# A change to a kernel

A Trainium2 kernel in Tile. Each change is traced through the code before it is run; then its result is given, and at the end why.

## The inputs

From the reference program:

~~~python
kernel_name = 'mk_conv_seq_d4_conv_nchw128_f8d26d'
~~~

The reference program's inputs, by name, type and shape:

~~~text
x: float32 [2, 128, 64, 64]
L0_conv_gn_w: float32 [128]
L0_conv_gn_b: float32 [128]
L0_conv_w_qkv: float32 [384, 128]
L0_conv_b_qkv: float32 [384]
L0_conv_w_proj: float32 [128, 128]
L0_conv_b_proj: float32 [128]
L1_conv_cv1_w: float32 [64, 128, 3, 3]
L1_conv_cv1_g: float32 [64]
L1_conv_cv1_b: float32 [64]
L1_conv_conv0_w: float32 [128, 64, 9, 9]
L1_conv_conv0_g: float32 [128]
L1_conv_conv0_b: float32 [128]
L1_conv_offx_w: float32 [18, 64, 3, 3]
L1_conv_offx_b: float32 [18]
L1_conv_offx_g: float32 [18]
L1_conv_offx_beta: float32 [18]
L1_conv_dscx_w: float32 [128, 64, 9]
L1_conv_dscx_b: float32 [128]
L1_conv_gnx_g: float32 [128]
L1_conv_gnx_b: float32 [128]
L1_conv_offy_w: float32 [18, 64, 3, 3]
L1_conv_offy_b: float32 [18]
L1_conv_offy_g: float32 [18]
L1_conv_offy_beta: float32 [18]
L1_conv_dscy_w: float32 [128, 64, 9]
L1_conv_dscy_b: float32 [128]
L1_conv_gny_g: float32 [128]
L1_conv_gny_b: float32 [128]
L1_conv_fuse_w: float32 [128, 384, 1, 1]
L1_conv_fuse_g: float32 [128]
L1_conv_fuse_b: float32 [128]
L2_conv_w1: float32 [128, 128, 3, 3]
L2_conv_b1: float32 [128]
L2_conv_w2: float32 [128, 128, 3, 3]
L2_conv_b2: float32 [128]
L3_conv_ln_w: float32 [128]
L3_conv_ln_b: float32 [128]
L3_conv_W_in: float32 [512, 128]
L3_conv_conv_w: float32 [256, 1, 4]
L3_conv_conv_b: float32 [256]
L3_conv_W_xp: float32 [40, 256]
L3_conv_W_dt: float32 [256, 8]
L3_conv_b_dt: float32 [256]
L3_conv_A_log: float32 [256, 16]
L3_conv_Dp: float32 [256]
L3_conv_W_out: float32 [128, 256]
L3_conv_W_fuse: float32 [128, 512]
L3_conv_b_fuse: float32 [128]
~~~

## The kernel

This version passes the check below. Parts that the changes do not touch are left out, as marked.

~~~python
from contextlib import ExitStack
import numpy as np
import concourse.bass as bass
import concourse.tile as tile
from concourse import mybir
from concourse.masks import make_identity
from concourse._compat import with_exitstack
F32 = mybir.dt.float32
F16 = mybir.dt.float16
BF16 = mybir.dt.bfloat16
F32R = mybir.dt.float32r
I32 = mybir.dt.int32
AF = mybir.ActivationFunctionType
ALU = mybir.AluOpType
AX = mybir.AxisListType
PSUM = bass.MemoryType.PSUM
P = 128
NB = 2
HW = 64
L = HW * HW
BLK = 512
NBLK = L // BLK
RB = BLK // HW
NH = 4
CH = P // NH
K9 = 9
KC = K9 // 2
HP = HW + 2
H8 = HW + 2 * KC
N_STATE = 16
DTR = 8
VEC = [
# ... lines 33 to 39 left out
VI = {n: i for i, n in enumerate(VEC)}
class Ctx:
    pass
def interior(g, b, r0=0, rows=HW):
    return g.xa[:, b, 1 + r0 : 1 + r0 + rows, 1 : 1 + HW]
def columns(g, b, w0, n):
    return g.xa[:, b, 1 : 1 + HW, 1 + w0 : 1 + w0 + n].rearrange("p h w -> p w h")
def img(t):
    return t.rearrange("p (r w) -> p r w", w=HW)
def vec(g, name):
    i = VI[name]
    return g.vecs[:, i : i + 1]
def group_affine(g, sm, ps_tile, mv, grp, gamma, beta, eps, unbias):
    nc = g.nc
    nc.tensor.matmul(ps_tile[:, 0:1], grp, mv[:, 0:1], start=True, stop=True)
    mg = sm.tile([P, 1], F32, name="ga_mg")
    nc.vector.tensor_copy(mg, ps_tile[:, 0:1])
    dm = sm.tile([P, 1], F32, name="ga_dm")
    nc.vector.tensor_sub(dm, mv[:, 0:1], mg)
    vt = sm.tile([P, 1], F32, name="ga_vt")
    nc.vector.scalar_tensor_tensor(vt, dm, dm, mv[:, 1:2], ALU.mult, ALU.add)
    nc.tensor.matmul(ps_tile[:, 1:2], grp, vt, start=True, stop=True)
    sd = sm.tile([P, 1], F32, name="ga_sd")
    nc.scalar.activation(sd, ps_tile[:, 1:2], AF.Sqrt, bias=eps, scale=unbias)
    rs = sm.tile([P, 1], F32, name="ga_rs")
    nc.vector.reciprocal(rs, sd)
    sc = sm.tile([P, 1], F32, name="ga_sc")
    nc.vector.tensor_mul(sc, rs, gamma)
    tm = sm.tile([P, 1], F32, name="ga_tm")
    nc.vector.tensor_mul(tm, mg, sc)
    sh = sm.tile([P, 1], F32, name="ga_sh")
    nc.vector.tensor_sub(sh, beta, tm)
    return sc, sh
def flat(ap):
    return ap.rearrange("p r w -> p (r w)")
def layer0(g, I):
    nc, tc = g.nc, g.tc
    with ExitStack() as ctx:
        w = ctx.enter_context(tc.tile_pool(name="l0w", bufs=1))
        dr = ctx.enter_context(tc.tile_pool(name="l0dr", bufs=1, space=bass.MemoryType.DRAM))
        wv = w.tile([P, P], F32, name="wv")
        nc.scalar.dma_start(wv, I["wvT"])
        wpt = w.tile([P, P], F32, name="wpt")
        nc.scalar.dma_start(wpt, I["wprojT"])
        wp3 = w.tile([96, NH, P], F32, name="wp3")
        nc.scalar.dma_start(wp3, I["wproj3"])
        flag = w.tile([1, 1], I32, name="flag")
        bo = w.tile([P, 1], F32, name="bo")
        q4 = [w.tile([P, L], F32, name=f"q4{i}") for i in range(2)]
        k4 = [w.tile([P, L // BLK, P], F32, name=f"k4{i}") for i in range(2)]
        qd = [dr.tile([P, L], F32, name=f"qd{b}") for b in range(NB)]
        kd = [dr.tile([P, L], F32, name=f"kd{b}") for b in range(NB)]
        v3 = [w.tile([P, L // P, NH, P], BF16, name=f"v3{b}") for b in range(NB)]
        with ExitStack() as pctx:
            pw = pctx.enter_context(tc.tile_pool(name="l0pw", bufs=1))
            sm = pctx.enter_context(tc.tile_pool(name="l0psm", bufs=2))
            cp = pctx.enter_context(tc.tile_pool(name="l0cp", bufs=3))
            psq = pctx.enter_context(tc.tile_pool(name="l0psq", bufs=3, space=PSUM))
            psg = pctx.enter_context(tc.tile_pool(name="l0psg", bufs=2, space=PSUM))
            wqk = pw.tile([P, 4, P], F32, name="wqk")
            nc.scalar.dma_start(wqk, I["wqkT"])
            grp = pw.tile([P, P], F32, name="grp")
            nc.scalar.dma_start(grp, I["grp_mod"])
            hsel = pw.tile([P, NH], F32, name="hsel")
            nc.scalar.dma_start(hsel, I["hsel"])
            top = pw.tile([P, NB, 2, NBLK], F32, name="top")
            cs = pw.tile([P, NBLK, 2, BLK], F32, name="cs")
            for k in range(NBLK):
                nc.scalar.dma_start(cs[:, k], I["cossin"][:, :, k * BLK : (k + 1) * BLK])
            bv = pw.tile([P, 1], F32, name="bv")
            nc.scalar.dma_start(bv, I["bv"].unsqueeze(1))
            pb = psg.tile([P, BLK], F32, name="pm")
# ... lines 112 to 115 left out
            def group_norm(b):
                st = sm.tile([P, NBLK, 6], F32, name="st")
                for k in range(NBLK):
                    nc.vector.bn_stats(st[:, k, :], interior(g, b, k * RB, RB).rearrange("p r w -> p r w"))
                mv = sm.tile([P, 2], F32, name="mv")
                nc.vector.bn_aggr(mv, st.rearrange("p k s -> p (k s)"))
                pg = psg.tile([P, BLK], F32, name="pm")
                n = float(P // 4 * L)
                sc, sh = group_affine(g, sm, pg, mv, grp, vec(g, "gn_w"), vec(g, "gn_b"), g.eps6, n / (n - 1.0))
                for k in range(NBLK):
                    xv = interior(g, b, k * RB, RB)
                    nc.scalar.activation(xv, xv, AF.Identity, bias=sh, scale=sc)
            def rotated(b, k, j):
                n1 = ("bq", "bk")[j]
                pq = psq.tile([P, 2, BLK], F32, name="pq")
                for i in range(2):
                    nc.tensor.matmul(pq[:, i, :], wqk[:, 2 * j + i, :], interior(g, b, k * RB, RB), start=True, stop=True)
                t1 = sm.tile([P, BLK], F32, name="rt1")
                nc.vector.scalar_tensor_tensor(t1, pq[:, 0, :], vec(g, n1), cs[:, k, 0, :], ALU.add, ALU.mult)
                t2 = sm.tile([P, BLK], F32, name="rt2")
                nc.vector.scalar_tensor_tensor(t2, pq[:, 1, :], vec(g, n1 + "s"), cs[:, k, 1, :], ALU.add, ALU.mult)
                t3 = cp.tile([P, BLK], F32, name="rt3")
# ... lines 138 to 142 left out
            def values(b, k):
                pv = psg.tile([P, BLK], F32, name="pm")
# ... lines 145 to 150 left out
                v32 = sm.tile([P, 4, NH, CH], F32, name="v32")
# ... lines 152 to 173 left out
            t4 = pw.tile([P, NB, 2], F32, name="t4")
            nc.vector.tensor_reduce(t4, top, AX.X, ALU.max)
            nc.vector.tensor_mul(t4, t4, t4)
            pn = psg.tile([P, BLK], F32, name="pm")
# ... lines 178 to 181 left out
            hn = pw.tile([1, NB, 2, NH], F32, name="hn")
            nc.vector.tensor_copy(hn.rearrange("p b j h -> p (b j h)"), pn[0:1, : NB * 2 * NH])
            pr = pw.tile([1, NB, NH], F32, name="pr")
            nc.vector.tensor_mul(pr, hn[:, :, 0, :], hn[:, :, 1, :])
            ok = pw.tile([1, NB, NH], F32, name="ok")
            nc.vector.tensor_scalar(ok, pr, 81.0, None, ALU.is_lt)
            okm = pw.tile([1, 1], F32, name="okm")
# ... lines 189 to 195 left out
def load_head(g, qd, kd, q4, k4, n):
    b, h = divmod(n, NH)
    rows = slice(h * CH, (h + 1) * CH)
    src = kd[b][rows, :].rearrange("p (j r m) -> p j r m", r=4, m=P)
    for r in range(4):
        g.nc.sync.dma_start(k4[n % 2][r * CH : (r + 1) * CH], src[:, :, r, :])
        g.nc.sync.dma_start(q4[n % 2][r * CH : (r + 1) * CH, :], qd[b][rows, :])
def attend(g, v3, wpt, bo, qd, kd, q4, k4):
    nc, tc = g.nc, g.tc
    NS = L // P
    GR = 2
    with ExitStack() as ctx:
        ap = ctx.enter_context(tc.tile_pool(name="l0ap", bufs=1))
        sm = ctx.enter_context(tc.tile_pool(name="l0asm", bufs=2))
        ep = ctx.enter_context(tc.tile_pool(name="l0ep", bufs=8))
        pss = ctx.enter_context(tc.tile_pool(name="l0pss", bufs=3, space=PSUM))
        psa = ctx.enter_context(tc.tile_pool(name="l0psa", bufs=2, space=PSUM))
        att = {}
        def scores(group):
            ps = pss.tile([P, GR, BLK], F32, name="ps")
            for i, (b, h, qb, kb) in enumerate(group):
                rows = slice((kb % 4) * CH, (kb % 4 + 1) * CH)
                nc.tensor.matmul(
                    ps[:, i, :], k4[h % 2][rows, kb // 4, :], q4[h % 2][rows, qb * BLK : (qb + 1) * BLK],
                    start=True, stop=True,
                )
            e = ep.tile([P, GR, BLK], F16, name="e16")
            n = len(group)
            nc.scalar.activation(e[:, :n, :], ps[:, :n, :], AF.Exp)
            return e
        acc = None
        def weigh(group, e):
            nonlocal acc
            for i, (b, h, qb, kb) in enumerate(group):
                if kb == 0:
                    acc = psa.tile([P, BLK], F32, name="acc")
                nc.tensor.matmul(acc, v3[b][:, kb, h, :], e[:, i, :], start=(kb == 0), stop=(kb == NS - 1))
                if kb == NS - 1:
                    normalise(b, h, qb, acc)
                    if h == NH - 1:
                        done.append((b, qb))
        def normalise(b, h, qb, acc):
            if qb == h == 0:
                att[b] = ap.tile([P, L], F32, name="att")
            rec = sm.tile([96, BLK], F32, name="rec")
# ... lines 241 to 243 left out
            parts = sm.tile([CH, 3, BLK], F32, name="parts")
# ... lines 245 to 251 left out
        def project(b, qb):
            pp = pss.tile([P, GR, BLK], F32, name="ps")
            nc.tensor.matmul(pp[:, 0, :], wpt, att[b][:, qb * BLK : (qb + 1) * BLK], start=True, stop=True)
            xv = interior(g, b, qb * RB, RB)
            nc.vector.scalar_tensor_tensor(xv, img(pp[:, 0, :]), bo, xv, ALU.add, ALU.add)
# ... lines 257 to 259 left out
        held, done = [], []
# ... lines 261 to 275 left out
def attend_any(g, v3, wp3, bo, qd, kd, q4):
    nc, tc = g.nc, g.tc
    NS = L // P
    with ExitStack() as ctx:
        big = ctx.enter_context(tc.tile_pool(name="l0big", bufs=1))
        sm = ctx.enter_context(tc.tile_pool(name="l0sm", bufs=2))
        at = ctx.enter_context(tc.tile_pool(name="l0at", bufs=2))
        pss = ctx.enter_context(tc.tile_pool(name="l0ps2", bufs=2, space=PSUM))
        pst = ctx.enter_context(tc.tile_pool(name="l0pst", bufs=2, space=PSUM))
        pso = ctx.enter_context(tc.tile_pool(name="l0pso", bufs=1, space=PSUM))
        id16 = big.tile([P, P], F16, name="id16")
        nc.vector.tensor_copy(id16, g.ident)
        for b in range(NB):
# ... lines 289 to 291 left out
            def scores(qt, h):
                rows = slice(h * CH, (h + 1) * CH)
                s16 = at.tile([P, L], F16, name="s16")
                mx = sm.tile([P, 4], F32, name="mx")
                for j in range(4):
                    ps = pss.tile([P, 2, BLK], F32, name="ps")
# ... lines 298 to 311 left out
                nm16 = sm.tile([P, 1], F16, name="nm16")
                with nc.allow_low_precision("the reference's softmax is in float16"):
                    nc.vector.tensor_reduce(nm16, mx, AX.X, ALU.max, negate=True)
                nm = sm.tile([P, 1], F32, name="nm")
                nc.vector.tensor_scalar(nm, nm16, 8.0, None, ALU.add)
                e16 = at.tile([P, L], F16, name="e16s")
                return s16, nm, e16
            for qt in range(NS):
                aT = sm.tile([96, NH, P], F32, name="aT")
                for h in range(NH):
                    s16, nm, e16 = scores(qt, h)
                    nc.scalar.activation(e16, s16, AF.Exp, bias=nm)
                    pt = at.tile([P, NS, P], F16, name="pt")
                    for j in range(4):
                        pp = pst.tile([P, 8, P], F16, name="pp")
# ... lines 327 to 330 left out
                    po = pso.tile([P, P], F32, name="po")
                    for s in range(NS):
                        nc.tensor.matmul(po, v3[b][:, s, h, :], pt[:, s, :], start=(s == 0), stop=(s == NS - 1))
                    rec = sm.tile([96, P], F32, name="recs")
# ... lines 335 to 337 left out
                pp = pso.tile([P, P], F32, name="pm")
# ... lines 339 to 342 left out
def layer1(g, I):
    nc, tc = g.nc, g.tc
    with ExitStack() as ctx:
        big = ctx.enter_context(tc.tile_pool(name="l1big", bufs=1))
        hz = big.tile([P, H8, H8], F32, name="hz")
        fw = big.tile([P, 3, P], F32, name="fw")
        nc.scalar.dma_start(fw, I["fuseT"])
        stem_and_wide(g, I, hz, fw)
        pp = ctx.enter_context(tc.tile_pool(name="l1p", bufs=1))
        grp = pp.tile([P, P], F32, name="grp1")
        nc.scalar.dma_start(grp, I["grp_div"])
        dsc = pp.tile([P, 2, P], F32, name="dsc")
        dsw = pp.tile([P, 2, KC, P], F32, name="dsw")
# ... lines 356 to 359 left out
        dr = ctx.enter_context(tc.tile_pool(name="l1dr", bufs=1, space=bass.MemoryType.DRAM))
        pos = dr.tile([64, L], F32, name="pos")
# ... lines 362 to 364 left out
def stem_and_wide(g, I, hz, fw):
    nc, tc = g.nc, g.tc
    RP = 16
    NP = HW // 2
    NQ = K9 // 3
    CW = (H8 - 2) // 2
    with ExitStack() as ctx:
        a = ctx.enter_context(tc.tile_pool(name="l1a", bufs=1))
        wk = ctx.enter_context(tc.tile_pool(name="l1awk", bufs=2))
        ps = ctx.enter_context(tc.tile_pool(name="l1ps", bufs=8, space=PSUM))
        cw = a.tile([P, 9, 64], F32, name="cw")
        nc.sync.dma_start(cw, I["cv1T"])
        w0 = a.tile([P, K9, NQ, 3, P], F32, name="w0")
# ... lines 378 to 385 left out
        w1 = a.tile([P, K9, NQ, P], F32, name="w1")
        comb = [a.tile([P, 2, HW, CW], F32, name=f"comb{i}") for i in range(3)]
# ... lines 388 to 390 left out
        def wide_weights(t0):
            g0, g1, g2 = (w0[:, t0 : t0 + 3, :, x, :] for x in range(3))
            u = w1[:, t0 : t0 + 3]
            nc.vector.tensor_add(u, g0, g2)
            nc.vector.tensor_add(u, u, g1)
            nc.vector.tensor_scalar(u, u, 0.5, None, ALU.mult)
            nc.vector.tensor_sub(g1, u, g1)
        def stem(k):
            r0 = k * RB
            pc = ps.tile([P, BLK], F32, name="m")
# ... lines 401 to 419 left out
        def product(m, x, b, k):
            half = slice(64 * b, 64 * b + 64)
            for dy in sorted(range(K9), key=lambda d: abs(d - KC)):
                i0, i1 = max(0, KC - dy - k * RP), min(RP, HW + KC - dy - k * RP)
                for q in range(NQ):
                    x0 = 3 * q + (x > 0)
                    r0 = k * RP + i0 + dy - KC
                    src = comb[(0, 1, 2, 0)[x]][half, x0 % 2, r0 : r0 + i1 - i0, x0 // 2 : x0 // 2 + NP]
                    w = w1[half, dy, q, :] if x == 1 else w0[half, dy, q, (0, 0, 1, 2)[x], :]
                    yield lambda m=m, w=w, src=src, i0=i0, i1=i1, f=(dy == KC and q == 0), l=(dy == 2 * KC and q == NQ - 1): (
                        nc.tensor.matmul(m[:, i0 * NP : i1 * NP], w, src, start=f, stop=l)
                    )
        def fuse(k, o):
            for b in range(NB):
                for h in range(2):
                    pf = ps.tile([P, BLK], F32, name="m")
                    nc.tensor.matmul(pf, fw[:, 0, :], flat(o[b][:, h * RB : (h + 1) * RB, :]), start=True, stop=True)
                    xv = interior(g, b, k * RP + h * RB, RB)
                    if h:
                        nc.scalar.copy(xv, img(pf))
                    else:
                        nc.vector.tensor_copy(xv, img(pf))
        with tc.manual_schedule():
# ... lines 443 to 447 left out
            for k in range(HW // RP):
                m, y, o = {}, {}, {}
                for n, x in enumerate((1, 2, 0, 3)):
                    for b in range(NB):
                        m[x, b] = ps.tile([P, BLK], F32, name="m")
# ... lines 453 to 455 left out
                    for b in range(NB):
                        if x == 1:
                            m1 = wk.tile([P, BLK], F32, name=f"m1{b}", bufs=1)
                            nc.scalar.copy(m1, m[1, b])
                            y[b] = [wk.tile([P, BLK], F32, name=f"y{i}{b}") for i in range(2)]
# ... lines 461 to 464 left out
                        else:
# ... lines 466 to 468 left out
                            if x == 0:
                                o[b] = wk.tile([P, RP, HW], F32, name=f"o{b}", bufs=1)
# ... lines 471 to 478 left out
def offsets(g, I, hz, pos):
    nc, tc = g.nc, g.tc
    with ExitStack() as ctx:
        a = ctx.enter_context(tc.tile_pool(name="l1o", bufs=1))
        sm = ctx.enter_context(tc.tile_pool(name="l1osm", bufs=2))
        ps = ctx.enter_context(tc.tile_pool(name="l1ops", bufs=2, space=PSUM))
        ow = a.tile([P, 9, 64], F32, name="ow")
        nc.scalar.dma_start(ow, I["offT"])
        ov = a.tile([P, 3], F32, name="ov")
        cmat = a.tile([P, 64], F32, name="cmat")
        grid = a.tile([P, NBLK // 2, BLK], F32, name="grid")
# ... lines 490 to 494 left out
        ob = a.tile([P, 1], F32, name="ob")
        nc.vector.scalar_tensor_tensor(ob, ov[:, 0:1], ov[:, 1:2], ov[:, 2:3], ALU.mult, ALU.add)
        yt = a.tile([64, L], F32, name="yt")
        def conv(k):
            pc = ps.tile([P, BLK], F32, name="pc")
            for t in range(9):
                dy, dx = divmod(t, 3)
                x0 = KC - 1 + dx
                for e in range(2):
                    y0 = (k + e) * RB + KC - 1 + dy
                    nc.tensor.matmul(
                        pc[64 * e : 64 * e + 64, :], ow[:, t, :], hz[:, y0 : y0 + RB, x0 : x0 + HW],
                        start=(t == 0), stop=(t == 8),
                    )
            return pc
        def place(k, pc):
            th = sm.tile([P, BLK], F32, name="th")
            nc.scalar.activation(th, pc, AF.Tanh, bias=ob, scale=ov[:, 0:1])
            pu = ps.tile([P, BLK], F32, name="pu")
# ... lines 514 to 516 left out
            y0 = sm.tile([P, BLK], F32, name="y0")
# ... lines 518 to 537 left out
def snakes(g, ctx, hz, pos, dsc, dsw, grp, fw):
    nc, tc = g.nc, g.tc
    CN = 4
    NT = KC
    FAR = KC + 1
    NCH = (HW + NT - 1 + CN - 1) // CN
    RING = 16
    sm = ctx.enter_context(tc.tile_pool(name="l1sm", bufs=2))
    om = ctx.enter_context(tc.tile_pool(name="l1om", bufs=3))
    bp = ctx.enter_context(tc.tile_pool(name="l1b", bufs=1))
    wk = ctx.enter_context(tc.tile_pool(name="l1wk", bufs=4))
    psb = ctx.enter_context(tc.tile_pool(name="l1psb", bufs=2, space=PSUM))
    psf = ctx.enter_context(tc.tile_pool(name="l1psf", bufs=4, space=PSUM))
    psa = ctx.enter_context(tc.tile_pool(name="l1psa", bufs=1, space=PSUM))
    lines = bp.tile([P, RING // CN, CN, 64], F32, name="lines")
    feat = bp.tile([P, NB, RING, NT, HW], F32, name="feat")
    oraw = bp.tile([P, NB, L], F32, name="oraw")
    hats = {}
    later = []
    sf = sm.tile([P, NB, NBLK, 6], F32, name="st2", bufs=1)
    def transposed(di, n):
        if di > 1 or n >= HW // CN:
            return
        pt = psb.tile([P, BLK], F32, name="pb")
        v = pt[:, : CN * 64].rearrange("p (i c) -> p i c", c=64)
        for i in range(CN):
            u = n * CN + i + KC
            for b in range(NB):
                half = slice(64 * b, 64 * b + 64)
                line = hz[half, KC : KC + HW, u] if di == 0 else hz[half, u, KC : KC + HW]
                nc.tensor.matmul(v[half, i, :], line, g.ident[half, half], start=True, stop=True)
        nc.scalar.mul(lines[:, n % (RING // CN)], v, -1.0)
    def positions(di, m):
        if di > 1:
            return
        hats[di, m] = wk.tile([P, 2, NT, CN, HW], F32, name="hats")
        for b in range(NB):
            for x in range(2):
                o = (32 * di + 9 * b + FAR * x) * L + m * CN * HW
                src = pos.rearrange("r x -> (r x)")[o : o + NT * (L - HW)].rearrange("(t x) -> t x", x=L - HW)
                nc.sync.dma_start(
                    hats[di, m][64 * b : 64 * b + 64, x].rearrange("p t i h -> p t (i h)"),
                    src[:, : CN * HW].partition_broadcast(64),
                )
    def hat(di, m):
        if di < 2:
            v = hats[di, m].rearrange("p x t i h -> p (x t i h)")
            nc.scalar.activation(v, v, AF.Abs, bias=vec(g, "npixel"))
            nc.vector.tensor_scalar(v, v, 1.0, 0.0, ALU.subtract, ALU.min)
    def sample(di, m, i):
        pf = [psf.tile([P, 2, NT, HW], F32, name="pf") for b in range(NB)]
# ... lines 589 to 615 left out
    def convolve(di, j, st):
        acc = [psa.tile([P, RB, HW], F32, name=f"acd{b}") for b in range(NB)]
# ... lines 618 to 642 left out
    def affine(di, st):
        mv = sm.tile([P, NB, 2], F32, name="mv1")
# ... lines 645 to 647 left out
        pg = psb.tile([P, BLK], F32, name="pb")
        nc.tensor.matmul(pg[:, 0:NB], grp, mv[:, :, 0], start=True, stop=True)
        t = [sm.tile([P, NB], F32, name=f"af{i}") for i in range(5)]
# ... lines 651 to 662 left out
    def share(di, b, j, c):
        v = {}
        def silu():
            v["o"] = om.tile([P, BLK], F32, name="osil2")
            src = oraw[:, b, j * BLK : (j + 1) * BLK]
            nc.scalar.activation(v["o"], src, AF.Silu, bias=c[1][:, b : b + 1], scale=c[0][:, b : b + 1])
            v["p"] = psb.tile([P, BLK], F32, name="pb")
            nc.tensor.matmul(v["p"], fw[:, 1 + di, :], v["o"], start=True, stop=True)
        def add():
            v["f"] = columns(g, b, j * RB, RB) if di == 0 else interior(g, b, j * RB, RB)
            nc.vector.tensor_add(v["f"], v["f"], img(v["p"]))
            if di == 1:
                nc.scalar.activation(v["f"], v["f"], AF.Silu, bias=vec(g, "fuse_b"), scale=vec(g, "fuse_g"))
        def stats():
            if di == 1:
                nc.vector.bn_stats(sf[:, b, j, :], v["f"].rearrange("p r w -> p r w"))
                if j == NBLK - 1:
                    gate_stats(g, sm, b, sf[:, b])
        return silu, add, stats
    def in_turn(blocks):
        turns = []
        for n in range(len(blocks) + 2):
            turns.append([blocks[n - k][k] for k in range(3) if 0 <= n - k < len(blocks)])
        return turns
    with tc.manual_schedule():
# ... lines 688 to 692 left out
        for n in range(2 * NCH):
            di, m = divmod(n, NCH)
            if m == 0:
                st = sm.tile([P, NB, NBLK, 6], F32, name="st1")
# ... lines 697 to 705 left out
            if n == NCH:
                c = affine(0, st0)
                later = in_turn([share(0, b, j, c) for j in range(NBLK) for b in range(NB)])
            for _ in range(3):
                if later:
                    for f in later.pop(0):
                        f()
        c = affine(1, st)
        later = in_turn([share(1, b, j, c) for b in range(NB) for j in range(NBLK)])
        for fs in later:
            for f in fs:
                f()
def gate_stats(g, sm, b, st):
    nc = g.nc
    mv = sm.tile([P, 2], F32, name="mv2")
    nc.vector.bn_aggr(mv, st.rearrange("p k s -> p (k s)"))
    nc.vector.tensor_scalar(g.stat[:, b, 0:1], mv[:, 0:1], -1.0, None, ALU.mult)
    den = sm.tile([P, 1], F32, name="den")
    nc.vector.tensor_scalar(den, mv[:, 1:2], 4.0 * L / (L - 1.0), 4.0e-4, ALU.mult, ALU.add)
    nc.vector.reciprocal(g.stat[:, b, 1:2], den)
def gate(g, b, r0, rows, e, xr, eng):
    nc = g.nc
    nc.sync.dma_start(xr, g.xs[b][:, r0 * HW : (r0 + rows) * HW])
    fu = interior(g, b, r0, rows)
    nc.scalar.activation(img(e), fu, AF.Square, bias=g.stat[:, b, 0:1])
    nc.scalar.activation(e, e, AF.Sigmoid, bias=g.half, scale=g.stat[:, b, 1:2])
    nc.vector.tensor_mul(img(e), img(e), fu)
    eng.tensor_add(fu, img(xr), img(e))
def pair_weights(g, I, pool, stage):
    nc = g.nc
    g.pw = []
    for n, scale in ((1, 1.0), (2, 1.0 / 3.0)):
        raw = stage.tile([P, 3, 3, P], F32, name=f"raw{n}")
        nc.scalar.dma_start(raw.rearrange("p y x o -> p (y x) o"), I[f"w{n}T"])
        u = pool.tile([P, 3, 4, P], F32, name=f"u{n}")
# ... lines 741 to 747 left out
def layer2(g, I):
    nc, tc = g.nc, g.tc
    RP = 16
    NP = HW // 2
    with ExitStack() as ctx:
        a = ctx.enter_context(tc.tile_pool(name="l2a", bufs=1))
        wk = ctx.enter_context(tc.tile_pool(name="l2wk", bufs=2))
        ps = ctx.enter_context(tc.tile_pool(name="l2ps", bufs=8, space=PSUM))
        b23 = a.tile([P, 1], F32, name="b23")
        nc.vector.tensor_scalar(b23, vec(g, "b2"), 1.0 / 3.0, None, ALU.mult)
        v = [[a.tile([P, 4, HP, NP], F32, name=f"v{j}{b}") for b in range(NB)] for j in range(2)]
# ... lines 759 to 762 left out
        mid = [a.tile([P, RP, HP], F32, name=f"mid{i}") for i in range(2)]
# ... lines 764 to 766 left out
        def combine(dst, k, src):
            o = dst[:, :, 1 + k * RP : 1 + (k + 1) * RP, :]
            d = [src[:, :, i : i + 2 * NP - 1 : 2] for i in range(4)]
            nc.vector.tensor_add(o[:, 1], d[1], d[2])
            nc.vector.tensor_sub(o[:, 2], d[2], d[1])
            nc.gpsimd.tensor_sub(o[:, 0], d[0], d[2])
            nc.gpsimd.tensor_sub(o[:, 3], d[1], d[3])
        def gated(b, k):
            if g.gates:
                t = v[1][1][:, k, 1:65, :].rearrange("p r i -> p (r i)")
                gate(g, b, k * RP, RP, t[:, :1024], t[:, 1024:], nc.gpsimd if b else nc.vector)
        def image_rows(b, k):
            return g.xa[:, b, 1 + k * RP : 1 + (k + 1) * RP, :]
        def block(step, j, b, k):
            m = {}
            for x in (1, 2, 0, 3):
                m[x] = ps.tile([P, BLK], F32, name="m")
# ... lines 784 to 789 left out
            m1 = wk.tile([P, BLK], F32, name="m1")
            nc.scalar.activation(m1, m[1], AF.Identity, bias=vec(g, "b1") if j == 0 else b23)
            y = [wk.tile([P, BLK], F32, name=f"y{i}") for i in range(2)]
# ... lines 793 to 812 left out
        NK = HW // RP
# ... lines 814 to 825 left out
def layer3(g, I, out):
    nc, tc = g.nc, g.tc
    NJ = 4
    ND = 3
    NNG = N_STATE // NJ
    HB = 3
    with ExitStack() as ctx:
        a = ctx.enter_context(tc.tile_pool(name="l3a", bufs=1))
        dr = ctx.enter_context(tc.tile_pool(name="l3dr", bufs=2, space=bass.MemoryType.DRAM))
        psd = ctx.enter_context(tc.tile_pool(name="l3psd", bufs=3, space=PSUM))
        psb = ctx.enter_context(tc.tile_pool(name="l3psb", bufs=2, space=PSUM))
        psy = ctx.enter_context(tc.tile_pool(name="l3psy", bufs=1, space=PSUM))
        psm = ctx.enter_context(tc.tile_pool(name="l3psm", bufs=2, space=PSUM))
        winz = a.tile([P, 2, P], F32, name="winz")
        nc.sync.dma_start(winz, I["winzT"])
        wxp = a.tile([P, 2, 40], F32, name="wxp")
        nc.sync.dma_start(wxp, I["wxpT"])
        wdt = a.tile([40, 2, P], F32, name="wdt")
        nc.sync.dma_start(wdt[32:40], I["wdtT"])
        am = a.tile([P, 2, 4, NNG], F32, name="am")
        nc.sync.dma_start(am, I["alog4"])
        onesm = a.tile([P, P], F32, name="onesm")
        nc.vector.memset(onesm, 1.0 / P)
        mt = a.tile([P, 2, 4, P], F32, name="mt")
        wcs = a.tile([P, 2, 4, P], F32, name="wcs")
        with ExitStack() as sctx:
            st = sctx.enter_context(tc.tile_pool(name="l3st", bufs=1))
            wout = st.tile([P, 2, P], F32, name="wout")
            nc.sync.dma_start(wout, I["wout"])
            wfu = st.tile([P, 4, P], F32, name="wfu")
            nc.sync.dma_start(wfu, I["wfuseT"])
            for hf in range(2):
                pw = psb.tile([P, BLK], F32, name="pbc")
                nc.tensor.matmul(pw, wout[:, hf, :], wfu.rearrange("p d o -> p (d o)"), start=True, stop=True)
                nc.vector.tensor_copy(mt[:, hf].rearrange("p d o -> p (d o)"), pw)
            winx = st.tile([P, 2, P], F32, name="winx")
            nc.sync.dma_start(winx, I["winX"])
            for hf in range(2):
                pw = psb.tile([P, BLK], F32, name="pbc")
                for s in range(4):
                    ws = st.tile([P, P], F32, name="ws", bufs=2)
# ... lines 867 to 869 left out
        d4 = ctx.enter_context(tc.tile_pool(name="l3d4", bufs=2))
        wk = ctx.enter_context(tc.tile_pool(name="l3wk", bufs=4))
        up = ctx.enter_context(tc.tile_pool(name="l3u", bufs=2))
        ck = ctx.enter_context(tc.tile_pool(name="l3ck", bufs=2))
        sel = a.tile([4 * N_STATE, 2 * NNG, NJ, 32], F32R, name="sel")
# ... lines 875 to 879 left out
        less = a.tile([2 * N_STATE, 32], F32R, name="less")
        nc.vector.tensor_scalar(less, g.ident[0:32, 0:32], -1.0, None, ALU.mult)
        fold = a.tile([P, 32], F32, name="fold")
        for j in range(NJ):
            nc.vector.tensor_copy(fold[32 * j : 32 * j + 32], g.ident[32 * j : 32 * j + 32, 32 * j : 32 * j + 32])
        ddp = a.tile([P, 2, P], F32, name="ddp")
        for hf in range(2):
            nc.vector.tensor_scalar(ddp[:, hf, :], g.ident, vec(g, f"dp_{hf}"), None, ALU.mult)
        hl = a.tile([P, 2, NNG, 4, 1], F32, name="hl")
        xns = [a.tile([P, HW + 2 * HB, HW], F32, name=f"xn{b}") for b in range(NB)]
        N = {}
        def ln_mean(b, k):
            N[k, "mean"] = psm.tile([P, BLK], F32, name="pm3")
            nc.tensor.matmul(N[k, "mean"], onesm, interior(g, b, k * RB, RB), start=True, stop=True)
        def ln_square(b, k):
            if b == 0:
                t = wk.tile([P, 4, BLK], F32, name="db")
                N[k, "xc"], N[k, "sq"] = t[:, 0, :], t[:, 1, :]
            else:
                N[k, "xc"] = ck.tile([P, BLK], F32, name="xc", bufs=1)
                N[k, "sq"] = ck.tile([P, BLK], F32, name="sq", bufs=1)
            xc = N[k, "xc"]
            nc.vector.tensor_sub(img(xc), interior(g, b, k * RB, RB), img(N[k, "mean"]))
            nc.scalar.activation(N[k, "sq"], xc, AF.Square)
        def ln_var(b, k):
            N[k, "var"] = psm.tile([P, BLK], F32, name="pm3")
            nc.tensor.matmul(N[k, "var"], onesm, N[k, "sq"], start=True, stop=True)
        def ln_scale(b, k):
            nc.scalar.activation(N[k, "sq"], N[k, "var"], AF.Ln, bias=g.eps5)
            nc.scalar.activation(N[k, "sq"], N[k, "sq"], AF.Exp, scale=-0.5)
            nc.gpsimd.tensor_mul(N[k, "xc"], N[k, "xc"], N[k, "sq"])
        def ln_store(b, k):
            xn = xns[b]
            nc.scalar.activation(
                flat(xn[:, HB + k * RB : HB + (k + 1) * RB, :]), N[k, "xc"], AF.Identity, bias=vec(g, "ln_b"), scale=vec(g, "ln_w")
            )
        def columns_halo(b):
            xn = xns[b]
            top, bot = xn[:, 0:HB, :], xn[:, HB + HW :, :]
            nc.gpsimd.tensor_copy(top[:, :, 1:], xn[:, HW : HW + HB, : HW - 1])
            nc.gpsimd.memset(top[:, :, 0:1], 0.0)
            nc.gpsimd.tensor_copy(bot[:, :, : HW - 1], xn[:, HB : 2 * HB, 1:])
            nc.gpsimd.memset(bot[:, :, HW - 1 :], 0.0)
        def rows_halo(b):
            nc.gpsimd.memset(xns[b][:, HB - 1, HW - HB :], 0.0)
            nc.gpsimd.memset(xns[b][:, HB + HW, :HB], 0.0)
        dirs = ((2, True, False), (3, True, True), (0, False, False), (1, False, True))
        blocks = [
            (b, nd, c)
            for b in range(NB)
            for nd in range(4)
            for c in (range(NBLK - 1, -1, -1) if dirs[nd][2] else range(NBLK))
        ]
        NBK = len(blocks)
        S = {}
        def window(blk, shift):
            b, nd, c = blk
            xn = xns[b]
            if dirs[nd][1]:
                r0 = HB - shift
                return xn[:, r0 : r0 + HW, c * RB : (c + 1) * RB].rearrange("p h w -> p w h")
            f0 = HB * HW + c * BLK - shift
            return flat(xn)[:, f0 : f0 + BLK]
        def shaped(blk, t):
            return img(t) if dirs[blk[1]][1] else t
        def conv(i, hf):
            blk = blocks[i]
            sgn = -1 if dirs[blk[1]][2] else 1
            pu = S[i]["pu", hf] = psm.tile([P, BLK], F32, name="pm3")
            for s in range(4):
                nc.tensor.matmul(shaped(blk, pu), wcs[:, hf, s, :], window(blk, sgn * s), start=(s == 0), stop=(s == 3))
        def conv_silu(i):
            u = S[i]["u"] = up.tile([P, 2, BLK], F32, name="u")
            for hf in range(2):
                nc.scalar.activation(u[:, hf, :], S[i].pop(("pu", hf)), AF.Silu, bias=vec(g, f"cb_{hf}"))
            nc.scalar.preload_act_table_set("natural_log_exp_and_others")
        def zproj(i):
            S[i]["pz"] = []
            for hf in range(2):
                pz = psm.tile([P, BLK], F32, name="pm3")
                nc.tensor.matmul(shaped(blocks[i], pz), winz[:, hf, :], window(blocks[i], 0), start=True, stop=True)
                S[i]["pz"].append(pz)
        def zproj_silu(i):
            z = S[i]["z"] = up.tile([P, 2, BLK], F32, name="z")
            for hf, pz in enumerate(S[i].pop("pz")):
                nc.scalar.activation(z[:, hf, :], pz, AF.Silu)
            nc.scalar.preload_act_table_set("natural_log_exp_and_others")
        def xproj(i):
            S[i]["px"] = px = psm.tile([P, BLK], F32, name="pm3")
            for hf in range(2):
                nc.tensor.matmul(px[:40, :], wxp[:, hf, :], S[i]["u"][:, hf, :], start=(hf == 0), stop=(hf == 1))
        def xproj_copy(i):
            px = S[i].pop("px")
            S[i]["xd"] = ck.tile([40, BLK], F32, name="xd", bufs=1)
            nc.scalar.copy(S[i]["xd"], px[:40, :])
            bc = S[i]["bc"] = ck.tile([4 * N_STATE, BLK], F32R, name="bc")
            nc.scalar.copy(bc[0:32], px[0:32, :])
        def bc_store(i):
            S[i]["bx"] = dr.tile([2 * N_STATE, BLK], F32, name="bx")
            nc.sync.dma_start(S[i]["bx"], S[i]["xd"][: 2 * N_STATE])
        def xproj_rest(i):
            pl = S[i]["pl"] = psm.tile([P, BLK], F32, name="pm3")
            for hf in range(2):
                nc.tensor.matmul(pl[:32, :], wxp[:, hf, 0:32], S[i]["u"][:, hf, :], start=(hf == 0), stop=False)
            nc.tensor.matmul(pl[:32, :], less, S[i]["bc"][0:32], start=False, stop=True)
        def rest_copy(i):
            nc.scalar.copy(S[i]["bc"][32:64], S[i].pop("pl")[0:32, :])
        def delta(i, hf):
            pdt = S[i]["pdt", hf] = psm.tile([P, BLK], F32, name="pm3")
            nc.tensor.matmul(pdt, wdt[32:40, hf, :], S[i]["xd"][32:40], start=True, stop=True)
        def softplus(i, hf):
            pdt = S[i].pop(("pdt", hf))
            dd = S[i]["dd", hf] = ck.tile([P, 2, BLK], F32, name="dd")
            nc.scalar.activation(dd[:, 1, :], pdt, AF.Abs, bias=vec(g, f"bdt_{hf}"))
            nc.scalar.activation(dd[:, 0, :], pdt, AF.Relu, bias=vec(g, f"bdt_{hf}"))
            nc.scalar.activation(dd[:, 1, :], dd[:, 1, :], AF.Exp, scale=-1.0)
            nc.scalar.activation(dd[:, 1, :], dd[:, 1, :], AF.Ln, bias=g.one)
        def spread(i, hf):
            s_ = S[i]
            dd = s_["dd", hf]
            nc.gpsimd.tensor_add(dd[:, 0, :], dd[:, 0, :], dd[:, 1, :])
            nc.gpsimd.tensor_mul(dd[:, 1, :], dd[:, 0, :], s_["u"][:, hf, :])
        def spread_store(i, hf):
            S[i]["dx", hf] = dr.tile([P, 2, BLK], F32, name="dx")
            nc.sync.dma_start(S[i]["dx", hf], S[i].pop(("dd", hf)))
        def spread_load(i, hf):
            s_ = S[i]
            dx = s_.pop(("dx", hf))
            dd4 = d4.tile([P, 2, 4, BLK], F32, name="dd4")
            for x in range(2):
                src = dx[:, x, :].rearrange("(q c) t -> c q t", c=32)
                for j in range(NJ):
                    nc.sync.dma_start(dd4[32 * j : 32 * j + 32, x], src)
            s_["d4", hf] = dd4
        def weights(k):
            i, hf, ng = groups[k]
            pb = psb.tile([P, BLK], F32, name="pbc")
            nc.tensor.matmul(pb, sel[:, ng].rearrange("p j c -> p (j c)"), S[i]["bc"], start=True, stop=True)
            G[k] = {"pb": pb}
        def copies(i, x, ng):
            t = S[i][x, ng] = ck.tile([P, BLK], F32, name=f"{x}4_{ng}", bufs=1)
            r0 = NJ * ng + (N_STATE if x == "c" else 0)
            for j in range(NJ):
                nc.sync.dma_start(t[32 * j : 32 * j + 32], S[i]["bx"][r0 + j].partition_broadcast(32))
        def db_dve(k):
            i, hf, ng = groups[k]
            x, n = G[k], ND
            x["db"] = wk.tile([P, 4, BLK], F32, name="db")
            nc.vector.tensor_tensor(
                x["db"][:, :n, :], x.pop("pb").unsqueeze(1).to_broadcast([P, n, BLK]), S[i]["d4", hf][:, 1, :n, :], ALU.mult
            )
        def db_pool(k):
            i, hf, ng = groups[k]
            x, n = G[k], ND
            nc.gpsimd.tensor_tensor(
                x["db"][:, n:, :], S[i]["b", ng].unsqueeze(1).to_broadcast([P, 4 - n, BLK]), S[i]["d4", hf][:, 1, n:, :], ALU.mult
            )
        def expo(k, q):
            i, hf, ng = groups[k]
            da = psd.tile([P, BLK], F32, name="da")
            nc.scalar.activation(da, S[i]["d4", hf][:, 0, q, :], AF.Exp, scale=am[:, hf, q, ng : ng + 1])
            G[k]["da", q] = da
        def scan(k, q):
            i, hf, ng = groups[k]
            d0, d1 = G[k].pop(("da", q)), G[k]["db"][:, q, :]
            if dirs[blocks[i][1]][2]:
                d0, d1 = d0[:, ::-1], d1[:, ::-1]
            first = i % NBLK == 0
            nc.vector.tensor_tensor_scan(d1, d0, d1, 0.0 if first else hl[:, hf, ng, q, :], ALU.mult, ALU.add)
        def keep(k, h):
            i, hf, ng = groups[k]
            last = 0 if dirs[blocks[i][1]][2] else BLK - 1
            qs = slice(2 * h, 2 * h + 2)
            nc.scalar.copy(hl[:, hf, ng, qs], G[k]["db"][:, qs, last : last + 1])
        def cmul(k, h):
            i, hf, ng = groups[k]
            v = G[k]["db"][:, 2 * h : 2 * h + 2, :]
            nc.gpsimd.tensor_mul(v, v, S[i]["c", ng].unsqueeze(1).to_broadcast([P, 2, BLK]))
        def sums(k):
            i, hf, ng = groups[k]
            if ng == 0:
                py = S[i]["y", hf] = psy.tile([P, BLK], F32, name="py")
                nc.tensor.matmul(py, ddp[:, hf, :], S[i]["u"][:, hf, :], start=True, stop=False)
            for q in range(4):
                nc.tensor.matmul(
                    S[i]["y", hf][32 * q : 32 * q + 32, :], fold, G[k]["db"][:, q, :],
                    start=False, stop=(ng == NNG - 1),
                )
            del G[k]
        def gate(i, hf):
            s_ = S[i]
            gt = s_["gt", hf] = ck.tile([P, BLK], F32, name="gt")
            nc.vector.tensor_tensor(gt, s_.pop(("y", hf)), s_["z"][:, hf, :], ALU.mult)
        def project(i):
            b, nd, c = blocks[i]
            s_ = S[i]
            pf = s_["pf"] = psm.tile([P, BLK], F32, name="pm3")
            s_["xv"] = columns(g, b, c * RB, RB) if dirs[nd][1] else interior(g, b, c * RB, RB)
            nc.tensor.matmul(img(pf), g.ident, s_["xv"], start=True, stop=False)
            for hf in range(2):
                nc.tensor.matmul(pf, mt[:, hf, dirs[nd][0], :], s_["gt", hf], start=False, stop=(hf == 1))
        def finish(i):
            b, nd, c = blocks[i]
            s_ = S.pop(i)
            if nd == 0:
                nc.scalar.activation(s_["xv"], img(s_["pf"]), AF.Identity, bias=vec(g, "b_fuse"))
            elif nd < 3:
                nc.scalar.copy(s_["xv"], img(s_["pf"]))
            else:
                res = ck.tile([P, BLK], F32, name="sq", bufs=1)
                nc.scalar.copy(res, s_["pf"])
                nc.sync.dma_start(out[b, :, c * BLK : (c + 1) * BLK], res)
        groups = [(i, hf, ng) for i in range(NBK) for hf in range(2) for ng in range(NNG)]
        G = {}
        def begin(i):
            if i < NBK:
                S[i] = {}
                if i % (4 * NBLK) == 0:
                    columns_halo(blocks[i][0])
                if i % (4 * NBLK) == 2 * NBLK:
                    rows_halo(blocks[i][0])
                conv(i, 0)
        def front_act(i, slot):
            if i < NBK:
                if slot == 0:
                    conv_silu(i)
                elif slot == 1:
                    xproj_copy(i)
                elif slot == 2:
                    softplus(i, 0)
                elif slot == 3:
                    softplus(i, 1)
                elif slot == 4:
                    rest_copy(i)
                elif slot == 5:
                    zproj_silu(i)
        def transfers(i, slot):
            if i < NBK:
                if slot == 2:
                    bc_store(i)
                elif slot == 4:
                    spread_store(i, 0)
                elif slot == 5:
                    spread_load(i, 0)
                    spread_store(i, 1)
            if slot == 0 and i - 1 < NBK:
                spread_load(i - 1, 1)
            for x, ahead in (("b", 3), ("c", 1)):
                j, ng = divmod(8 * (i - 1) + slot + ahead, 8)
                if ng < NNG and 0 < j < NBK:
                    copies(j, x, ng)
        def front_pe(i, slot):
            if i < NBK:
                if slot == 1:
                    xproj(i)
                elif slot == 2:
                    delta(i, 0)
                elif slot == 3:
                    delta(i, 1)
                elif slot == 4:
                    xproj_rest(i)
                elif slot == 5:
                    zproj(i)
            if i + 1 < NBK:
                if slot == 6:
                    begin(i + 1)
                elif slot == 7:
                    conv(i + 1, 1)
        def front_pool(i, slot):
            if i < NBK:
                if slot in (3, 4):
                    spread(i, slot - 3)
        LN = {6: ln_mean, 7: ln_square, 8: ln_var, 9: ln_scale, 10: ln_store}
        def next_norm(i, slot):
            for j, s in ((i, slot), (i - 1, slot + 8)):
                b, k = divmod(j, 4 * NBLK)
                k -= 4 * NBLK - 2 - NBLK
                if j >= 0 and b + 1 < NB and 0 <= k < NBLK and s in LN:
                    LN[s](b + 1, k)
        with tc.manual_schedule():
# ... lines 1160 to 1162 left out
            for t in range(NBLK + 1):
                for s in LN:
                    if 0 <= t - s // 8 < NBLK:
                        LN[s](0, t - s // 8)
            begin(0)
            conv(0, 1)
            for slot in range(8):
                front_pe(0, slot)
                front_act(0, slot)
                front_pool(0, slot)
            bc_store(0)
            for hf in range(2):
                spread_store(0, hf)
            spread_load(0, 0)
            for ng in range(NNG):
                copies(0, "b", ng)
                copies(0, "c", ng)
            weights(0)
            weights(1)
            db_dve(0)
            db_pool(0)
            units = [(k, q) for k in range(len(groups)) for q in range(4)]
            AHEAD = 2
            for u in range(AHEAD):
                expo(*units[u])
            for k in range(len(groups) + 6):
# ... lines 1189 to 1193 left out
                if k + 2 < len(groups):
                    weights(k + 2)
                for q in range(4):
                    if 4 * k + q + AHEAD < len(units):
# ... lines 1198 to 1207 left out
                if more:
                    db_dve(k + 1)
                    db_pool(k + 1)
                if ended:
                    cmul(k - 1, 1)
                front_pe(i + 1, slot)
                front_act(i + 1, slot)
                front_pool(i + 1, slot)
                if i >= 1 and i <= NBK:
                    if slot == 3:
                        project(i - 1)
                    elif slot == 4:
                        finish(i - 1)
                if live:
# ... lines 1222 to 1227 left out
def body(ctx, tc, I, out, layers=(0, 1, 2, 3), dump=None):
# ... lines 1229 to 1231 left out
    keep = ctx.enter_context(tc.tile_pool(name="keep", bufs=1))
    g.xa = keep.tile([P, NB, HP, HP], F32, name="xa")
# ... lines 1234 to 1240 left out
    g.vecs = keep.tile([P, len(VEC)], F32, name="vecs")
    nc.scalar.dma_start(g.vecs, I["vecs"])
    g.ident = keep.tile([P, P], F32, name="ident")
    make_identity(nc, g.ident)
    cst = keep.tile([P, 4], F32, name="cst")
# ... lines 1246 to 1250 left out
    with tc.tile_pool(name="l2w", bufs=1) as pool:
        with tc.tile_pool(name="l2stage", bufs=1) as stage:
            pair_weights(g, I, pool, stage)
        dr = ctx.enter_context(tc.tile_pool(name="dr", bufs=1, space=bass.MemoryType.DRAM))
        g.xs = [dr.tile([P, L], F32, name=f"xs{b}") for b in range(NB)]
        g.stat = pool.tile([P, NB, 2], F32, name="stat")
# ... lines 1257 to 1261 left out
        elif 1 in layers:
            with tc.tile_pool(name="l1g", bufs=1) as gp:
                t = gp.tile([P, 2, L], F32, name="t")
# ... lines 1265 to 1271 left out
def _constants():
# ... lines 1273 to 1279 left out
    sign = np.tile(np.array([-1.0, 1.0], np.float32), P // 2)[:, None]
# ... lines 1281 to 1318 left out
    for hf in range(2):
# ... lines 1320 to 1353 left out
def kernel(**inputs):
    import concourse.bacc as bacc
    from concourse.bass_utils import run_bass_kernel_spmd
    nc = bacc.Bacc("TRN2", target_bir_lowering=False, num_devices=1)
    arrays, aps = {}, {}
    for name, a in _arrays(inputs).items():
        arrays[f"in_{name}"] = a
        aps[name] = nc.dram_tensor(f"in_{name}", a.shape, mybir.dt.from_np(a.dtype), kind="ExternalInput").ap()
    out = nc.dram_tensor("out_0", (NB, P, L), F32, kind="ExternalOutput").ap()
# ... lines 1363 to 1367 left out
~~~

## The check

Each version is built for the chip and then run in the instruction-level simulator with its race detector on. The run must end, and the outputs must be finite and agree with the reference within bounds. A version can fail by a data race, a semaphore race, a deadlock, NaN or inf, wrong values, a read of memory that it has not written, or a refusal by the build. The simulator fills memory that was never written with NaN and refuses most reads of bytes that still belong to an earlier tile. Tile gives a tile its slot at its first write; tiles of one tag take their slots in the order in which the code first writes them, while other ready work may be reordered; a deadlock over slots is found when the kernel is built.

## Change 1, to the kernel above

~~~diff
--- before.py
+++ after.py
@@ -923,7 +923,7 @@
         def rows_halo(b):
             nc.gpsimd.memset(xns[b][:, HB - 1, HW - HB :], 0.0)
             nc.gpsimd.memset(xns[b][:, HB + HW, :HB], 0.0)
-        dirs = ((2, True, False), (3, True, True), (0, False, False), (1, False, True))
+        dirs = ((0, False, False), (2, True, False), (3, True, True), (1, False, True))
         blocks = [
             (b, nd, c)
             for b in range(NB)
@@ -1094,10 +1094,10 @@
         def begin(i):
             if i < NBK:
                 S[i] = {}
-                if i % (4 * NBLK) == 0:
+                if i % (4 * NBLK) in (0, 3 * NBLK):
+                    rows_halo(blocks[i][0])
+                if i % (4 * NBLK) == NBLK:
                     columns_halo(blocks[i][0])
-                if i % (4 * NBLK) == 2 * NBLK:
-                    rows_halo(blocks[i][0])
                 conv(i, 0)
         def front_act(i, slot):
             if i < NBK:
@@ -1160,27 +1160,34 @@
             tc.keep_in_program_order(nc.scalar.preload_act_table_set("natural_log_exp_and_others"))
             nc.scalar.activation(am, am, AF.Exp)
             nc.vector.tensor_scalar(am, am, -1.0, None, ALU.mult)
-            for t in range(NBLK + 1):
+            for t in range(NBLK + 2):
                 for s in LN:
                     if 0 <= t - s // 8 < NBLK:
                         LN[s](0, t - s // 8)
-            begin(0)
-            conv(0, 1)
-            for slot in range(8):
-                front_pe(0, slot)
-                front_act(0, slot)
-                front_pool(0, slot)
-            bc_store(0)
-            for hf in range(2):
-                spread_store(0, hf)
-            spread_load(0, 0)
-            for ng in range(NNG):
+                if t == 1:
+                    begin(0)
+                    conv(0, 1)
+                slot = t - 2
+                if slot == 6:
+                    for k in range(2):
+                        weights(k)
+                    db_dve(0)
+                    db_pool(0)
+                if slot >= 0:
+                    front_pe(0, slot)
+                    front_act(0, slot)
+                    front_pool(0, slot)
+                if slot == 1:
+                    bc_store(0)
+                elif slot in (3, 4):
+                    spread_store(0, slot - 3)
+                    if slot == 3:
+                        spread_load(0, 0)
+                        copies(0, "b", 0)
+                        copies(0, "c", 0)
+            for ng in range(1, NNG):
                 copies(0, "b", ng)
                 copies(0, "c", ng)
-            weights(0)
-            weights(1)
-            db_dve(0)
-            db_pool(0)
             units = [(k, q) for k in range(len(groups)) for q in range(4)]
             AHEAD = 2
             for u in range(AHEAD):
~~~

### Trace

1. Hunks in diff order.
 - `dirs`: the order over `nd` becomes rows forward, columns forward, columns reversed, rows reversed. This touches `blocks`, `window`, `shaped`, `conv`, `scan`, `keep`, `project` and `finish`.
 - `begin`: `rows_halo` moves to i % 32 in (0, 24), and `columns_halo` to i % 32 == 8. This touches the rows of `xns[b]` outside the image.
 - Prologue: the layer-norm loop runs t = 0..9. `begin(0)` and `conv(0, 1)` sit at t = 1, and slots 0..7 of block 0 at t = 2..9. `weights`, `db_dve` and `db_pool` sit before slot 6; the stores, the load and the first `copies` sit at slots 1, 3 and 4. Tags: `pm3` (pool `psm`, bufs=2), `db` (bufs=4), `pbc` (bufs=2), `dd`, `dx`, `bx`, `dd4`.

2. `dirs`, meaning. `dirs[nd][0]` selects `mt[:, hf, dirs[nd][0], :]`, so each direction keeps its own weight. The four pairs (index, flags) are the old ones, permuted. `finish` adds `b_fuse` at nd == 0 whichever direction that is. At nd == 3 it writes `out[b, :, c * BLK : ...]`, which needs a row layout; `dirs[3]` is still `(1, False, True)`. Only the fp32 order of addition changes. `first = i % NBLK == 0` still restarts the scan at each direction.

3. Are the halos right?
 - Block 0, c = 0: f0 = 3*64 - s, s up to 3, reads the last three elements of row 2. `memset(xns[b][:, HB - 1, HW - HB :], 0.0)` writes exactly those.
 - Block 8 is the first column block. `columns_halo` fills rows 0..2 and 67..69 completely before `conv(8, 0)`, and every row of `xns[0]` is stored by then.
 - Block 24 is reversed, c = 7: the window ends at most three elements into row 67, and `rows_halo` at 24 zeroes them after the columns are done.
 - For b = 1, block 32 gives i % 32 = 0, hence rows; its norms run from j = 22 to about 30, before `begin(32)` at slot 6 of i = 30.
 The halo question closes on `in (0, 3 * NBLK)`.

4. Is the input of block 0 stored at t = 1? Stages 8, 9 and 10 have s // 8 = 1, so at t = 1 they run for k = 0. `ln_store(0, 0)` writes rows 3..10. `conv(0, ·)` reads rows 3..10 plus the halo; `zproj(0)` reads the same rows. At t = 8, `begin(1)` reads block c = 1, stored at t = 2. No unwritten read here.

5. Block 0's later data:
 - `xproj_copy` at slot 1 precedes `bc_store(0)`.
 - `softplus(0, 0)` at slot 2 and `spread(0, 0)` at slot 3 precede `spread_store(0, 0)`.
 - That store precedes `spread_load(0, 0)`.
 - `copies(0, "b", 0)` follows `bc_store`.
 - `rest_copy` at slot 4 completes `bc[32:64]`, before `weights(0)` at slot 6.
 - `db_dve(0)` has `pb` and `dd4`; `db_pool(0)` has `S[0]["b", 0]`.
 - `spread_load(0, 1)` still comes from `transfers(1, 0)`.
 Every name is set before use. The `db` tiles of the norms end at `ln_store`, issued one trip later, so four buffers cover them.

6. Does the `pm3` tag, with two slots, suffice? Slots A and B, in code order:
 - t = 0: mean0 takes A; `ln_square(0, 0)` reads it.
 - t = 1: mean1 takes B and is read by `ln_square(0, 1)`; var0 takes A and is read by `ln_scale(0, 0)`. Then `conv(0, 0)` writes `pu` for hf = 0 in one slot, and `conv(0, 1)` writes `pu` for hf = 1 in the other. The only reader of both is `conv_silu(0)`.
 - t = 2: the LN loop comes first. `ln_mean(0, 2)` asks for a third `pm3` while both are held. `conv_silu(0)` comes later in the same trip, in `front_act(0, 0)`.

7. Can the reader still run? ScalarE's code order at t = 2 is:
 - `nc.scalar.activation(N[k, "sq"], xc, AF.Square)` for k = 2,
 - the Ln and Exp of `ln_scale(0, 1)`,
 - the Identity of `ln_store(0, 1)`,
 - then the two Silu of `conv_silu(0)`.
 Square for k = 2 needs `xc`, which VectorE computes from mean2. Mean2 needs a slot that only Silu frees. var1, for the Ln, waits behind mean2 as well, since the tag's first writes keep code order. With ScalarE held to code order there is a cycle: Silu behind Square, Square behind mean2, mean2 behind Silu. The Trainium skill's PSUM page says that ScalarE's queue is strict FIFO, so an emitted order of that kind cannot be escaped at run time.

8. Is ScalarE's order the code's order? The block stands under `with tc.manual_schedule():`. Pipelines written by hand inside such blocks (`in_turn`, which puts `silu` of n ahead of `add` of n - 1; `AHEAD = 2`; the `LN` slots) make sense if the order written is the order emitted. On the other side, `tc.keep_in_program_order(...)` around one preload hints that some instructions may move, and ordinary ready work may be reordered. If the builder may lift Silu over Square, both `pu` tiles are released, mean2 and var1 get slots, and the cycle vanishes. The printed code does not define `manual_schedule`, so this remains the uncertain link.

9. How did the old prologue fare by the same count? All LN trips finished before `begin(0)`, and `front_act(0, 0)` followed `conv(0, 1)` with no `pm3` request between them. At most two were live, so the code order itself was feasible. The new order inserts two requests, mean2 and var1, between the writes and their reader.

10. Remaining trips. At t = 3..7 each mean is read by the same trip's `ln_square` and each var by `ln_scale`; then one front product (two for `zproj`) is written and read in the same trip. At t = 8, var7 is read before `conv(1, 0)`; at t = 9 no norm remains, so `conv(1, 1)` takes the second slot. Only t = 2 overcommits. `pbc`: `weights(0)` and `weights(1)` hold two, and `db_dve(0)` reads the first.

11. Weighing. Values, halos and first reads are sound. The one fault is the third `pm3` tile at t = 2 while two unread `pu` tiles fill the tag, with the reader behind a dependent Square on ScalarE. If the manual schedule keeps code order per engine, the build should report a deadlock over slots before anything else. If ready work can pass, the version should run and agree with the reference. The forecast leans to the deadlock.

Verdict before the run: it deadlocks (chance of passing: 40 in 100).

### Result

The version deadlocked.

~~~text
DeadlockException: Deadlock detected!
Tile pm3_40817 (needed by I-40818, InstMatmult from kernel.py::893) is waiting for a slot of tag 'pm3' (without tag= or offset=, a tile's tag is its name) of pool 'l3psm' (bufs=2); all of that tag's slots are held by pm3_40807, pm3_40812.
If the tiles on a line above must be live at the same time, raise bufs= for their tag or give some of them another tag.
  line 1370, in kernel: with tile.TileContext(nc) as tc:
~~~

## Trying a fix

Step 6 found it: the holders `pm3_40807` and `pm3_40812` are the two `pu` tiles, and `pm3_40817`, wanted by I-40818 at line 893, is mean2 from `ln_mean(0, 2)`. The convolutions must follow trip 2's norm requests and directly precede `conv_silu(0)`.

~~~diff
--- before.py
+++ after.py
@@ -1165,5 +1165,5 @@
                     if 0 <= t - s // 8 < NBLK:
                         LN[s](0, t - s // 8)
-                if t == 1:
+                if t == 2:
                     begin(0)
                     conv(0, 1)
~~~

At t = 2, mean2 and var1 are now requested and read before both `pu` tiles are written, and `front_act(0, 0)` reads those in the same trip. Later trips hold at most two `pm3` tiles; `pbc`, `db` and `dd` also fit their counts. The overlap of norms with block 0 stays. The remaining risk is a fault in the reordered directions, halos or early transfers that the build error hid; the recount of halo rows finds none. Chance of passing: 88 in 100.

The patched version passed the check.

The run confirms that the order of requests for `pm3` was the fault and that the rest of the change passes; it was not run on a chip. The patch cures the fault and gives up only the place of block 0's convolutions in trip 1. "must follow trip 2's norm requests" is too strong: the slot 0 front work could instead stand ahead of the norm loop, so that `conv_silu(0)` frees both tiles first.

## Why change 1 failed

The deciding rule is that inside `with tc.manual_schedule():` an engine keeps the order of the code, so the Silu stays behind the Square that needs mean2. A third tile can get no slot when its request comes before the reader of the two that fill the tag, and that reader in turn waits for it. Before the change, every norm trip had finished before `begin(0)`, so no norm tile was requested between the two convolutions and their Silu.

On a chip. The build stops while the instructions are being ordered, so no program exists and nothing reaches a chip.

The trace in hindsight. The forecast was right. Steps 6 and 7 decided it, and both hold. Step 5's count of the `db` tiles stands: recounted, at most two norm tiles overlap, and `db_dve(0)` adds one after the last `ln_store`, so four buffers cover them. Step 8 left open whether ScalarE's order is the code's order inside `manual_schedule`; the result shows that the Silu was not lifted far enough to free a slot. The patched version bears out steps 3 to 5 on halos, stored inputs and early transfers, as far as the check goes.

To carry over. When a change interleaves two pipelines that share one tag, count the tag's tiles that still have a reader to come at each new request. Where they fill the tag, check that the last reader of one of them can run without the new tile. A reader that stands before the request in the code can do so if neither it nor anything it has to wait for needs a slot that is still held; one that stands after it cannot where its engine keeps the code's order and an earlier instruction there needs the new tile.
